# A change to a kernel

A Trainium2 kernel in Tile. Each change is traced through the code before it is run; then its result is given, and at the end why.

## The inputs

The reference program's inputs, by name, type and shape:

~~~text
x: float32 [8, 192, 64, 64]
L0_conv_w1: float32 [24, 192]
L0_conv_b1: float32 [24]
L0_conv_a1: float32 [1]
L0_conv_w2: float32 [24, 192]
L0_conv_b2: float32 [24]
L0_conv_a2: float32 [1]
L0_conv_wa: float32 [192, 192]
L0_conv_ba: float32 [192]
L0_conv_aa: float32 [1]
L1_conv_m0: float32 [192, 3, 1]
L1_conv_m1: float32 [192, 3, 3]
L1_conv_m2: float32 [192, 3, 3]
L1_conv_m3: float32 [192, 1, 3]
L1_conv_b0: float32 [192, 3, 1]
L1_conv_b1: float32 [192, 3, 1]
L1_conv_b2: float32 [192, 3, 1]
L1_conv_b3: float32 [192, 1, 1]
L1_conv_f0: float32 [192, 3, 1]
L1_conv_f1: float32 [192, 3, 1]
L1_conv_f2: float32 [192, 3, 1]
~~~

## The kernel

This version passes the check below. Parts that the changes do not touch are left out, as marked.

~~~python
from collections import deque
from contextlib import ExitStack
import concourse.bass as bass
import concourse.tile as tile
from concourse import mybir
from concourse.masks import make_identity
from concourse._compat import with_exitstack
F32 = mybir.dt.float32
AF = mybir.ActivationFunctionType
ALU = mybir.AluOpType
AX = mybir.AxisListType
PSUM = bass.MemoryType.PSUM
@with_exitstack
def kernel_body(
    ctx: ExitStack,
# ... lines 16 to 24 left out
    ba: bass.AP,
# ... lines 26 to 30 left out
    c0: bass.AP,
    c1: bass.AP,
    c2: bass.AP,
    c3: bass.AP,
    f0: bass.AP,
    f1: bass.AP,
    f2: bass.AP,
    out: bass.AP,
):
    nc = tc.nc
    B, C, H, W = x.shape
    N = H * W
    CR = w1t.shape[1]
    F = 512
    NB = N // F
    NC = NB // 2
    R = C // 3
    STEPS = 16
    IMG = NB * STEPS
    LEAD = STEPS + 6
# ... lines 51 to 59 stand in the diff
    dens = ctx.enter_context(tc.tile_pool(name="dens", bufs=1))
    ps_sc = ctx.enter_context(tc.tile_pool(name="ps_sc", bufs=1, space=PSUM))
    ps_mx = ctx.enter_context(tc.tile_pool(name="ps_mx", bufs=1, space=PSUM))
    ps_acc = ctx.enter_context(tc.tile_pool(name="ps_acc", bufs=1, space=PSUM))
    ps_m = ctx.enter_context(tc.tile_pool(name="ps_m", bufs=1, space=PSUM))
    ctx.enter_context(tc.manual_schedule())
    def load(t, b, c):
        for s in range(2):
# ... lines 68 to 74 stand in the diff
        load(t, b, c)
        xi[what, b, c] = t
    def leave(b, c, what):
        free["xi"] += 1
        xi.pop((what, b, c))
    visit(0, 0, "st")
    visit(0, 1, "st")
    ident = const.tile([128, 128], F32, name="ident")
    make_identity(nc, ident)
    gavg = const.tile([128, 128], F32, name="gavg")
    gq = gavg.rearrange("p (s a b) -> p s a b", s=2, b=2)
    idq = ident.rearrange("p (s a b) -> p s a b", s=2, b=2)
    gs = const.tile([128, R // 2], F32, name="gs")
    nc.vector.tensor_tensor(gs, idq[:, 0, :, 0], idq[:, 0, :, 1], ALU.add)
    nc.vector.tensor_tensor(gs, gs, idq[:, 1, :, 0], ALU.add)
    nc.vector.tensor_tensor(gs, gs, idq[:, 1, :, 1], ALU.add)
    nc.vector.tensor_scalar(gs, gs, 0.25, None, ALU.mult)
    for s in range(2):
        for i in range(2):
            nc.vector.tensor_copy(gq[:, s, :, i], gs)
    slope = const.tile([128, 3], F32, name="slope")
    for i, a in enumerate((a1, a2, aa)):
        nc.scalar.dma_start(out=slope[:, i : i + 1], in_=a.partition_broadcast(128))
    nslope = const.tile([128, 3], F32, name="nslope")
    nc.vector.tensor_scalar(nslope, slope, -1.0, None, ALU.mult)
    w1r = const.tile([128, 3, 128], F32, name="w1r")
    w2r = const.tile([128, 3, 128], F32, name="w2r")
    wa_sb = const.tile([128, 3, C], F32, name="wa_sb")
    bq = const.tile([128, 2], F32, name="bq")
    bk = const.tile([128, 2], F32, name="bk")
    ba_row = const.tile([128, C], F32, name="ba_row")
    one_row = const.tile([128, 128], F32, name="one_row")
    for t in (w1r, w2r, bq, ba_row, one_row):
        nc.vector.memset(t, 0.0)
    nc.vector.memset(one_row[0:1], 1.0)
    nc.vector.memset(one_row[R : R + 1], 1.0)
    nc.vector.tensor_reduce(out=bk[:, 0:1], in_=ident[:, CR::32], axis=AX.X, op=ALU.add)
    for k in range(4):
        nc.scalar.dma_start(out=bq[32 * k : 32 * k + CR, 0:1], in_=b1.unsqueeze(1))
        nc.scalar.dma_start(out=bk[32 * k : 32 * k + CR, 0:1], in_=b2.unsqueeze(1))
    for t in (bq, bk):
        nc.vector.tensor_scalar(t[:, 1:2], t[:, 0:1], -1.0, None, ALU.mult)
    st = dens.tile([128, 6 * CR + 4 * C], F32, tag="z", name="stage")
    s1 = st[:, 0 : 3 * CR].rearrange("p (g o) -> p g o", g=3)
    s2 = st[:, 3 * CR : 6 * CR].rearrange("p (g o) -> p g o", g=3)
    sa = st[:, 6 * CR : 6 * CR + 3 * C].rearrange("p (g o) -> p g o", g=3)
    sb = st[:, 6 * CR + 3 * C :]
    for s in range(2):
        p = slice(R * s, R * s + R)
# ... lines 124 to 126 left out
        nc.scalar.dma_start(out=sb[R * s : R * s + 1], in_=ba.unsqueeze(0))
    for k in range(4):
        at = slice(32 * k, 32 * k + CR)
        nc.vector.tensor_copy(w1r[:, :, at], s1)
        p = slice(R * (k % 2), R * (k % 2) + R)
        nc.vector.tensor_copy(w2r[p, :, at], s2[p])
    for g in range(3):
        nc.vector.tensor_copy(
            wa_sb[:, g, :].rearrange("p (h r) -> p h r", h=3),
            sa[:, g, :].rearrange("p (r h) -> p h r", h=3),
        )
    for s in range(2):
        p = slice(R * s, R * s + 1)
        nc.vector.tensor_copy(
            ba_row[p].rearrange("p (h r) -> p h r", h=3),
            sb[p].rearrange("p (r h) -> p h r", h=3),
        )
    negmax = const.tile([128, 4, 128], F32, name="negmax")
    nc.gpsimd.memset(negmax, 0.0)
    mm = const.tile([128, 3, 24], F32, name="mm")
    cb = const.tile([128, 3, 10], F32, name="cb")
    ff = const.tile([128, 3, 9], F32, name="ff")
    for src, dst, at, n in (
        (m0, mm, 0, 3), (m1, mm, 3, 9), (m2, mm, 12, 9), (m3, mm, 21, 3),
        (c0, cb, 0, 3), (c1, cb, 3, 3), (c2, cb, 6, 3), (c3, cb, 9, 1),
        (f0, ff, 0, 3), (f1, ff, 3, 3), (f2, ff, 6, 3),
    ):
        for s in range(2):
            nc.scalar.dma_start(
                out=dst[R * s : R * s + R, :, at : at + n],
                in_=src.rearrange("(r g) i j -> r g (i j)", g=3),
            )
    wsp = const.tile([128, 3, 24], F32, name="wsp")
    tf = const.tile([128, 3, 9], F32, name="tf")
    la = const.tile([128, 3, 3], F32, name="la")
    lb = const.tile([128, 3, 3], F32, name="lb")
    lc = const.tile([128, 3, 9], F32, name="lc")
    sp = dens.tile([128, 6, 3, 24], F32, tag="s", name="sp")
    e = sp[:, 0]
    nc.vector.scalar_tensor_tensor(e, mm, -1.0, mm, ALU.mult, ALU.max)
    nc.scalar.activation(e, e, AF.Exp, scale=-1.0)
    d = sp[:, 1]
    nc.vector.tensor_scalar(d, e, 2.0, None, ALU.add)
    nc.vector.reciprocal(d, d)
    s = sp[:, 2]
    nc.vector.tensor_tensor(s, e, d, ALU.mult)
    z = sp[:, 3]
    nc.vector.tensor_tensor(z, s, s, ALU.mult)
    p = sp[:, 4]
    nc.vector.tensor_scalar(p, z, 1.0 / 15.0, None, ALU.mult)
    for k in (13.0, 11.0, 9.0, 7.0, 5.0, 3.0):
        nc.vector.scalar_tensor_tensor(p, p, 1.0 / k, z, ALU.add, ALU.mult)
    nc.vector.scalar_tensor_tensor(p, p, 1.0, s, ALU.add, ALU.mult)
    nc.vector.tensor_scalar(d, mm, 0.0, None, ALU.max)
    nc.vector.scalar_tensor_tensor(wsp, p, 2.0, d, ALU.mult, ALU.add)
    nc.scalar.activation(tf, ff, AF.Tanh)
    q = sp[:, 5, :, 0:3]
    nc.vector.tensor_copy(lb, cb[:, :, 3:6])
    for j in range(3):
        w1j = wsp[:, :, 3 + j : 12 : 3]
        nc.vector.tensor_tensor(
            lc[:, :, j::3], w1j, tf[:, :, j : j + 1].to_broadcast([128, 3, 3]), ALU.mult
        )
        nc.vector.tensor_tensor(
            q, w1j, cb[:, :, j : j + 1].to_broadcast([128, 3, 3]), ALU.mult
        )
        nc.vector.tensor_tensor(lb, lb, q, ALU.add)
        dst = q if j else la
        nc.vector.tensor_tensor(
            dst, w1j, wsp[:, :, j : j + 1].to_broadcast([128, 3, 3]), ALU.mult
# ... lines 197 to 208 stand in the diff
    late = []
    def job(parts, first=False):
        (jobs.appendleft if first else jobs.append)(parts)
    def request(kind, fn):
        loads.append((kind, fn))
    def run_due(t):
        todo = due.get(t, [])
        i = 0
# ... lines 217 to 223 stand in the diff
        now[0] = t
        run_due(t)
        while jobs and guest[0] <= t:
            parts = jobs.popleft()
            guest[0] = t + parts[-1][0]
            for k, fn, cost in parts:
                at(t + k, fn, cost)
            run_due(t)
        held = set()
        for kind, fn in list(loads):
            if free[kind] > 0 and kind not in held:
                loads.remove((kind, fn))
# ... lines 236 to 249 stand in the diff
    norms = {}
    def norm_stat(key, k, src):
        if key not in stats:
            stats[key] = small.tile(
                [128, 24, 6], F32, tag="st", bufs=3, name=f"st_{key[0]}_{key[1]}"
            )
        nc.vector.bn_stats(stats[key][:, k, :], src)
    def norm_end(key, n, t, then=None):
        nm = f"{key[0]}_{key[1]}"
        cell = {}
        def first():
            mv = cell["mv"] = small.tile([128, 2], F32, tag="mv", name=f"mv_{nm}")
            nc.vector.bn_aggr(mv, stats.pop(key)[:, 0:n, :])
            pm = cell["pm"] = ps_m.tile([128, 2, F], F32, tag="m", name=f"pm_{nm}")
            nc.tensor.matmul(pm[:, 0, 0:2], lhsT=gavg, rhs=mv, start=True, stop=True)
        def second():
            mv, pm = cell["mv"], cell["pm"]
            res = cell["res"] = small.tile([128, 2], F32, tag="nrm", bufs=4, name=f"nrm_{nm}")
            nc.vector.tensor_copy(res, pm[:, 0, 0:2])
            dv = small.tile([128, 2], F32, tag="dv", name=f"dv_{nm}")
            nc.vector.tensor_tensor(dv[:, 0:1], mv[:, 0:1], res[:, 0:1], ALU.subtract)
            nc.vector.tensor_tensor(dv[:, 0:1], dv[:, 0:1], dv[:, 0:1], ALU.mult)
            nc.vector.tensor_copy(dv[:, 1:2], dv[:, 0:1])
            nc.tensor.matmul(pm[:, 1, 0:2], lhsT=gavg, rhs=dv, start=True, stop=True)
        def third():
            res, pm = cell["res"], cell["pm"]
            ve = cell["ve"] = small.tile([128, 1], F32, tag="ve", name=f"ve_{nm}")
            nc.vector.tensor_tensor(ve, res[:, 1:2], pm[:, 1, 0:1], ALU.add)
            nc.vector.tensor_scalar(ve, ve, 1e-5, None, ALU.add)
            sq = cell["sq"] = small.tile([128, 1], F32, tag="sq", name=f"sq_{nm}")
            nc.scalar.activation(sq, ve, AF.Sqrt)
            at(now[0] + 1, fourth, 1.0)
        def fourth():
            res, ve, sq = cell["res"], cell["ve"], cell["sq"]
            rq = small.tile([128, 1], F32, tag="rq", name=f"rq_{nm}")
            nc.vector.reciprocal(rq, sq)
            nc.vector.tensor_tensor(rq, rq, ve, ALU.mult)
            nc.vector.tensor_tensor(rq, rq, sq, ALU.add)
            nc.vector.tensor_scalar(rq, rq, 0.5, None, ALU.mult)
# ... lines 289 to 308 stand in the diff
    def prelu(dst, src, nm, bias, nslope):
        n = 1
        for k in src.shape[1:]:
            n *= k
        parts = []
        for i in range(2):
            u = work.tile([128, 768], F32, tag=f"pr{i}", name=f"pr{i}_{nm}")
            parts.append(u)
        for u, sign, k in zip(parts, (1.0, -1.0), (0, 1)):
            u = u[bias[1], 0:n] if bias else u[:, 0:n]
            if len(src.shape) == 3:
                u = u.rearrange("p (a n) -> p a n", a=src.shape[1])
            if bias:
                nc.scalar.activation(
                    u, src, AF.Relu, bias=bias[0][bias[1], k : k + 1], scale=sign
                )
            else:
                nc.scalar.activation(u, src, AF.Relu, scale=sign)
        def last():
            for i, d in enumerate(dst):
                m = n // len(dst)
                a, c_ = (
                    u[bias[1] if bias else slice(0, 128), m * i : m * i + m] for u in parts
                )
                if len(d.shape) == 3:
                    a, c_ = (u.rearrange("p (a n) -> p a n", a=d.shape[1]) for u in (a, c_))
                nc.vector.scalar_tensor_tensor(d, c_, nslope, a, ALU.mult, ALU.add)
        return last
    def keys(b, c, what, done=None):
        t = xi[what, b, c]
        cell = {}
        def begin():
            if b not in kt:
                kt[b] = kpool.tile([128, N // 4], F32, tag="k", name=f"k_{b}")
# ... lines 343 to 354 stand in the diff
        job([(0, begin, 0.0), (1, lambda: cell["last"](), 0.7)])
    def queries(b, c, what, done=None):
        t = xi[what, b, c]
# ... lines 358 to 370 stand in the diff
            if done:
# ... lines 372 to 378 stand in the diff
            (0, begin, 0.0), (1, lambda: cell[0](), 0.7), (1, lambda: half(1), 0.0),
            (2, lambda: cell[1](), 0.7),
        ])
    def values(b, c, i, what, done=None):
        t = xi[what, b, c]
        cell = {}
        def begin():
            if (b, c) not in vt:
                v = vt[b, c] = vpool.tile([128, 2, 4, C + 1], F32, tag="v", name=f"v_{b}_{c}")
                nc.gpsimd.memset(v[:, :, :, C : C + 1], 1.0)
            v = vt[b, c]
            pv = ps_m.tile([128, 2, F], F32, tag="m", name=f"pv_{b}_{c}_{i}")
            for j in range(2):
                k = 2 * i + j
                for g in range(4):
                    for s in range(2):
                        p = slice(R * s, R * s + R)
# ... lines 396 to 402 stand in the diff
                [v[:, s, 2 * i : 2 * i + 2, 0:C] for s in range(2)],
                pv[:, :, 0 : 2 * C], f"v_{b}_{c}_{i}", None, nslope[:, 2:3],
            )
            if done:
                done()
        job([(0, begin, 0.0), (1, lambda: cell["last"](), 1.1)])
    rowmax = {}
    def tile_of(q, n, j):
        a = (n % 2) * 256 + (j % 2) * 128
        return q[:, j // 2, a : a + 128]
    def max_step(m):
        b, n, i = m // IMG, m % IMG // STEPS, m % STEPS
        if b >= B:
            return
        if i == 0:
            rowmax[b, n] = small.tile([128, 4, 4], F32, tag="rm", bufs=3, name=f"rm_{b}_{n}")
        j, k = divmod(i, 4)
        sc = ps_mx.tile([128, 2, F], F32, tag="mx", name=f"mx_{b}_{n}_{i}")
        for s in range(2):
            g = 2 * (k % 2) + s
            r = slice(32 * g, 32 * g + CR)
            u = (k // 2) * F
            nc.tensor.matmul(
                sc[:, s, :], lhsT=tile_of(qt[b, n // 2], n, j)[r], rhs=kt[b][r, u : u + F],
# ... lines 427 to 433 left out
    def max_end(b, n):
        rm = small.tile([128, 4], F32, tag="rn", name=f"rn_{b}_{n}")
        nm = negmax
        cell = {}
        def collect():
            nc.vector.tensor_reduce(
                out=rm, in_=rowmax.pop((b, n)), axis=AX.X, op=ALU.max, negate=True
            )
            nc.vector.tensor_copy(nm[:, :, CR::32], rm.unsqueeze(2).to_broadcast([128, 4, 4]))
        def turn():
            pt = cell["pt"] = ps_m.tile([128, 2, F], F32, tag="m", name=f"pt_{b}_{n}")
            for t in range(4):
                nc.tensor.transpose(pt[:, 0, t * 128 : (t + 1) * 128], nm[:, t, :], ident)
        def add():
            u = (n % 2) * 256
            q = qt[b, n // 2][:, :, u : u + 256]
            nc.vector.tensor_tensor(
                q, q, cell["pt"][:, 0, :].rearrange("p (s t) -> p s t", s=2), ALU.add
            )
        def begin():
            collect()
            job([(0, turn, 0.0), (1, add, 0.7)], first=True)
        at(now[0], begin, 0.4)
    ex = {}
    acc = {}
    xc = {}
# ... lines 460 to 466 stand in the diff
            r = slice(32 * g, 32 * g + CR + 1)
            k = (p // 2) * 128
            nc.tensor.matmul(
                sc[:, s, :], lhsT=kt[b][r, k : k + 128], rhs=qt[b, n // 2][r, :, u : u + 256],
                start=True, stop=True,
            )
        return lambda: nc.scalar.activation(e, sc, AF.Exp)
    def attend(t):
        b, n, p = t // IMG, t % IMG // STEPS, t % STEPS
        if p == 0:
            acc[b, n] = ps_acc.tile([128, 4, 256], F32, tag="acc", name=f"acc_{b}_{n}")
        a, e = acc[b, n], ex.pop(t)
        v = vt[b, 2 * (p // 8) + p % 2]
        for s in range(2):
            for j in range(4):
                nc.tensor.matmul(
                    a[:, j, 0 : C + 1], lhsT=e[:, s, j * 128 : j * 128 + 128],
                    rhs=v[:, s, p // 2 % 4, :],
                    start=p == 0 and s == 0 and j % 2 == 0, stop=p == STEPS - 1 and s == 1,
# ... lines 486 to 489 left out
    def finish(b, n, t):
        a = acc.pop((b, n))
        rc = small.tile([128, 4], F32, tag="rc", name=f"rc_{b}_{n}")
        o = work.tile([128, 2, 3, 2, R], F32, tag="o", name=f"o_{b}_{n}")
        cell = {}
        def evacuate():
            nc.vector.reciprocal(rc, a[:, :, C])
            for j in range(4):
                dst = o[:, j % 2, :, j // 2, :]
                src = a[:, j, 0:C].rearrange("p (g r) -> p g r", g=3)
                if j % 2:
                    nc.vector.tensor_scalar(dst, src, rc[:, j : j + 1], None, ALU.mult)
                else:
                    nc.scalar.activation(dst, src, AF.Copy, scale=rc[:, j : j + 1])
        def turn():
            po = cell["po"] = ps_m.tile([128, 4, 256], F32, tag="m", name=f"po_{b}_{n}")
            for k in range(2):
                for g in range(3):
                    nc.tensor.transpose(
# ... lines 509 to 648 stand in the diff
            for g in range(3):
                at(now[0] + 3 + 2 * g, lambda g=g: stat(g), 0.7)
        def stat(g):
            norm_stat((b, 0), 3 * c + g, xi["st", b, c][:, g, :])
            if g == 2:
                leave(b, c, "st")
                then()
        at(t, lambda: request("xi", begin))
    def use(b, c, what, t, k, q, v):
        left = [k + q + 2 * v]
        def done():
            left[0] -= 1
            if not left[0]:
# ... lines 662 to 669 stand in the diff
            if q:
                queries(b, c, what, done)
            if v:
                for i in range(2):
                    values(b, c, i, what, done)
        at(t, lambda: request("xi", begin))
    def prepare(b, t):
        seen = []
# ... lines 678 to 687 stand in the diff
            use(b, c, "v", t + 112 + 6 * (c - 2), 0, 0, 1)
# ... lines 689 to 701 stand in the diff
        for g in range(3):
            norm_stat((0, 0), 3 * c + g, xi["st", 0, c][:, g, :])
        leave(0, c, "st")
    def settle():
# ... lines 706 to 712 stand in the diff
        settle()
    for m in range(LEAD):
        max_step(m)
        settle()
# ... lines 717 to 723 stand in the diff
        b = t // IMG
        if t % IMG == 0:
            within(b, t)
            if b + 1 < B:
                prepare(b + 1, t)
        now[0] = t
        run = scores(t + 1) if t + 1 < last else None
        max_step(t + LEAD)
        if run:
            run()
# ... lines 734 to 740 stand in the diff
    import numpy as _np
    import concourse.bacc as _bacc
    import concourse.tile as _tile
    from concourse import mybir as _mybir
    from concourse.bass_utils import run_bass_kernel_spmd as _run
    given = [
        ("x", inputs["x"]),
        ("w1t", inputs["L0_conv_w1"].T),
        ("b1", inputs["L0_conv_b1"]),
        ("a1", inputs["L0_conv_a1"]),
        ("w2t", inputs["L0_conv_w2"].T),
        ("b2", inputs["L0_conv_b2"]),
        ("a2", inputs["L0_conv_a2"]),
        ("wat", inputs["L0_conv_wa"].T),
        ("ba", inputs["L0_conv_ba"]),
        ("aa", inputs["L0_conv_aa"]),
    ]
    for name in ("m0", "m1", "m2", "m3", "b0", "b1", "b2", "b3", "f0", "f1", "f2"):
        given.append((f"den_{name}", inputs[f"L1_conv_{name}"]))
    nc = _bacc.Bacc("TRN2", target_bir_lowering=False, num_devices=1)
    arrays, args = {}, []
    for name, a in given:
        a = _np.ascontiguousarray(a)
        arrays[f"in_{name}_dram"] = a
        args.append(nc.dram_tensor(f"in_{name}_dram", a.shape, _mybir.dt.from_np(a.dtype), kind="ExternalInput").ap())
    shape, dtype = (inputs["x"].shape, "float32")
    dt = _mybir.dt.from_np(_np.dtype(dtype))
    args.append(nc.dram_tensor("out_0_dram", shape, dt, kind="ExternalOutput").ap())
# ... lines 769 to 772 left out
~~~

## The check

Each version is built for the chip and then run in the instruction-level simulator with its race detector on. The run must end, and the outputs must be finite and agree with the reference within bounds. A version can fail by a data race, a semaphore race, a deadlock, NaN or inf, wrong values, a read of memory that it has not written, or a refusal by the build. The simulator fills memory that was never written with NaN and refuses most reads of bytes that still belong to an earlier tile. Tile gives a tile its slot at its first write; tiles of one tag take their slots in the order in which the code first writes them, while other ready work may be reordered; a deadlock over slots is found when the kernel is built.

## Change 1, to the kernel above

~~~diff
--- before.py
+++ after.py
@@ -51,9 +51,10 @@
     xv = x.rearrange("b (r g) y z -> b r g (y z)", g=3)
     ov = out.rearrange("b (r g) y z -> b r g (y z)", g=3)
     const = ctx.enter_context(tc.tile_pool(name="const", bufs=1))
-    xpool = ctx.enter_context(tc.tile_pool(name="xpool", bufs=NC + 1))
+    xpool = ctx.enter_context(tc.tile_pool(name="xpool", bufs=3))
     xin = ctx.enter_context(tc.tile_pool(name="xin", bufs=2))
     vpool = ctx.enter_context(tc.tile_pool(name="vpool", bufs=NC + 2))
+    fold = ctx.enter_context(tc.tile_pool(name="fold", bufs=1))
     kpool = ctx.enter_context(tc.tile_pool(name="kpool", bufs=2))
     work = ctx.enter_context(tc.tile_pool(name="work", bufs=1))
     small = ctx.enter_context(tc.tile_pool(name="small", bufs=2))
@@ -68,7 +69,7 @@
             at = s * N // 2 + c * F
             nc.sync.dma_start(out=t[R * s : R * s + R], in_=xv[b, :, :, at : at + F])
     xi = {}
-    free = {"xi": 2, "xc": NC + 1, "z": 1}
+    free = {"xi": 2, "xc": 3, "z": 1}
     def visit(b, c, what):
         free["xi"] -= 1
         t = xin.tile([128, 3, F], F32, tag="xi", name=f"xi_{what}_{b}_{c}")
@@ -197,12 +198,21 @@
         )
         if j:
             nc.vector.tensor_tensor(la, la, q, ALU.add)
+    wx = const.tile([128, 3, 2, 3], F32, name="wx")
+    bx = const.tile([128, 2, 3, 2, 3], F32, name="bx")
+    nc.vector.tensor_copy(wx[:, :, 0, :], wsp[:, :, 0:3])
+    nc.vector.tensor_copy(wx[:, :, 1, :], la)
+    for i, k in enumerate((-0.5, 0.5)):
+        nc.vector.scalar_tensor_tensor(
+            bx[:, i, :, 0, :], wsp[:, :, 0:3], k, cb[:, :, 0:3], ALU.mult, ALU.add
+        )
+        nc.vector.scalar_tensor_tensor(bx[:, i, :, 1, :], la, k, lb, ALU.mult, ALU.add)
     due = {}
     now = [0]
     def at(t, fn, cost=0.0):
         due.setdefault(max(t, now[0]), []).append((fn, cost))
-    backlog = deque()
-    credit = [0.0]
+    credit = {"DVE": 0.0, "ACT": 0.0}
+    units = deque()
     jobs = deque()
     guest = [0]
     loads = deque()
@@ -217,7 +227,7 @@
         while i < len(todo):
             fn, cost = todo[i]
             fn()
-            credit[0] -= cost
+            credit["DVE"] -= cost
             i += 1
         due.pop(t, None)
     def work_off(t, rate):
@@ -236,14 +246,7 @@
                 fn()
             else:
                 held.add(kind)
-        credit[0] = min(credit[0] + rate, 2 * rate)
-        while backlog and credit[0] > 0:
-            fn, cost, kind = backlog[0]
-            if kind and not free[kind]:
-                break
-            backlog.popleft()
-            fn()
-            credit[0] -= cost
+        density_step(t, rate)
         while late:
             late.pop(0)()
     stats = {}
@@ -289,20 +292,66 @@
             nc.vector.reciprocal(res[:, 1:2], rq)
             norms[key] = res
             if key[1] == 1:
-                sh = small.tile([128, 2], F32, tag="sh", name=f"sh_{nm}")
+                nmr = small.tile([128, 1], F32, tag="nmr", name=f"nmr_{nm}")
                 nc.vector.scalar_tensor_tensor(
-                    sh[:, 0:1], rq, 0.5, res[:, 0:1], ALU.mult, ALU.add
-                )
-                nc.vector.scalar_tensor_tensor(
-                    sh[:, 1:2], rq, -0.5, res[:, 0:1], ALU.mult, ALU.add
-                )
-                norms[key] = res, sh
+                    nmr, res[:, 0:1], -1.0, res[:, 1:2], ALU.mult, ALU.mult
+                )
+                wn = small.tile([128, 3, 2, 3], F32, tag="wn", name=f"wn_{nm}")
+                nc.vector.tensor_scalar(wn, wx, res[:, 1:2], None, ALU.mult)
+                bn = small.tile([128, 2, 3, 2, 3], F32, tag="bn", name=f"bn_{nm}")
+                for i in range(2):
+                    nc.vector.scalar_tensor_tensor(
+                        bn[:, i].rearrange("p a b c -> p (a b c)"),
+                        wx.rearrange("p a b c -> p (a b c)"), nmr,
+                        bx[:, i].rearrange("p a b c -> p (a b c)"), ALU.mult, ALU.add,
+                    )
+                norms[key] = wn, bn
             if then:
                 then()
         at(t, lambda: job([(0, first, 0.4), (1, second, 0.8), (2, third, 0.4)]))
-    def normalise(b, c, what):
-        t, res = xi[what, b, c], norms[b, 0]
-        nc.gpsimd.tensor_scalar(t, t, res[:, 0:1], res[:, 1:2], ALU.subtract, ALU.mult)
+    wf = {}
+    def weights(b, then):
+        res = norms[b, 0]
+        cell = {}
+        def scale():
+            for k, src, n in (("q", w1r, 2), ("k", w2r, 1), ("v", wa_sb, 1)):
+                d = wf[k, b] = fold.tile(
+                    [128, 3, src.shape[2]], F32, tag=f"w{k}", bufs=n, name=f"w{k}_{b}"
+                )
+                nc.scalar.activation(d, src, AF.Copy, scale=res[:, 1:2])
+            mb = cell["mb"] = fold.tile([128, 128], F32, tag="mb", name=f"mb_{b}")
+            nc.vector.tensor_copy(mb, res[:, 0:1].to_broadcast([128, 128]))
+        def products():
+            pf = cell["pf"] = ps_m.tile([128, 2, F], F32, tag="m", name=f"pf_{b}")
+            p = slice(0, R)
+            for g in range(3):
+                nc.tensor.matmul(
+                    pf[:, 0, 0:2], lhsT=wf["q", b][p, g, :], rhs=res[p, 0:2],
+                    start=g == 0, stop=g == 2,
+                )
+            for g in range(3):
+                nc.tensor.matmul(
+                    pf[:, 0, 2:4], lhsT=wf["k", b][:, g, :], rhs=res[:, 0:2],
+                    start=g == 0, stop=g == 2,
+                )
+            for g in range(3):
+                nc.tensor.matmul(
+                    pf[:, 1, 0:C], lhsT=cell["mb"][p], rhs=wf["v", b][p, g, :],
+                    start=g == 0, stop=g == 2,
+                )
+        def offsets():
+            pf = cell["pf"]
+            for k, src, at_, n in (("bq", bq, 0, 2), ("bk", bk, 2, 1)):
+                d = wf[k, b] = fold.tile([128, 2], F32, tag=k, bufs=n, name=f"{k}_{b}")
+                nc.vector.tensor_tensor(
+                    d[:, 0:1], src[:, 0:1], pf[:, 0, at_ : at_ + 1], ALU.subtract
+                )
+                nc.vector.tensor_scalar(d[:, 1:2], d[:, 0:1], -1.0, None, ALU.mult)
+            d = wf["ba", b] = fold.tile([128, C], F32, tag="ba", name=f"ba_{b}")
+            nc.vector.tensor_tensor(d, ba_row, pf[:, 1, 0:C], ALU.subtract)
+            then()
+        at(now[0], scale, 0.3)
+        at(now[0] + 1, lambda: job([(0, products, 0.0), (1, offsets, 1.0)]))
     kt = {}
     vt = {}
     qt = {}
@@ -343,12 +392,12 @@
             pk = ps_m.tile([128, 2, F], F32, tag="m", name=f"pk_{b}_{c}")
             for g in range(3):
                 nc.tensor.matmul(
-                    pk[:, 0, :], lhsT=w2r[:, g, :], rhs=t[:, g, :], start=g == 0, stop=g == 2
+                    pk[:, 0, :], lhsT=wf["k", b][:, g, :], rhs=t[:, g, :], start=g == 0, stop=g == 2
                 )
             p = slice(64 * (c % 2), 64 * (c % 2) + 64)
             u = (c // 2) * F
             cell["last"] = prelu(
-                [kt[b][p, u : u + F]], pk[p, 0, :], f"k_{b}_{c}", (bk, p), nslope[p, 1:2]
+                [kt[b][p, u : u + F]], pk[p, 0, :], f"k_{b}_{c}", (wf["bk", b], p), nslope[p, 1:2]
             )
             if done:
                 done()
@@ -358,13 +407,13 @@
         every = slice(0, 128)
         cell = {}
         def begin():
-            q = qt[b, c] = work.tile([128, 2, F], F32, tag="q", bufs=3, name=f"q_{b}_{c}")
+            q = qt[b, c] = work.tile([128, 2, F], F32, tag="q", bufs=2, name=f"q_{b}_{c}")
             pq = cell["pq"] = ps_m.tile([128, 2, F], F32, tag="m", name=f"pq_{b}_{c}")
             for g in range(3):
                 for s in range(2):
                     p = slice(R * s, R * s + R)
                     nc.tensor.matmul(
-                        pq[:, s, :], lhsT=w1r[p, g, :], rhs=t[p, g, :],
+                        pq[:, s, :], lhsT=wf["q", b][p, g, :], rhs=t[p, g, :],
                         start=g == 0, stop=g == 2,
                     )
             half(0)
@@ -372,7 +421,7 @@
                 done()
         def half(s):
             cell[s] = prelu(
-                [qt[b, c][:, s, :]], cell["pq"][:, s, :], f"q_{b}_{c}_{s}", (bq, every),
+                [qt[b, c][:, s, :]], cell["pq"][:, s, :], f"q_{b}_{c}_{s}", (wf["bq", b], every),
                 nslope[:, 0:1],
             )
         job([
@@ -396,7 +445,7 @@
                         nc.tensor.matmul(
                             pv[:, s, j * C : j * C + C],
                             lhsT=t[p, g, k * 128 : k * 128 + 128] if g < 3 else one_row[p],
-                            rhs=wa_sb[p, g, :] if g < 3 else ba_row[p],
+                            rhs=wf["v", b][p, g, :] if g < 3 else wf["ba", b][p],
                             start=g == 0, stop=g == 3,
                         )
             cell["last"] = prelu(
@@ -460,7 +509,7 @@
     def scores(t):
         b, n, p = t // IMG, t % IMG // STEPS, t % STEPS
         sc = ps_sc.tile([128, 2, F], F32, tag="sc", name=f"sc_{b}_{n}_{p}")
-        e = ex[t] = work.tile([128, 2, F], F32, tag="e", bufs=3, name=f"e_{b}_{n}_{p}")
+        e = ex[t] = work.tile([128, 2, F], F32, tag="e", bufs=2, name=f"e_{b}_{n}_{p}")
         u = (n % 2) * 256
         for s in range(2):
             g = 2 * (p % 2) + s
@@ -509,140 +558,201 @@
                         po[:, g, k * 128 : k * 128 + 128],
                         o[:, k, g].rearrange("p s r -> p (s r)"), ident,
                     )
-        u = slice((n % 2) * 256, (n % 2) * 256 + 256)
+        u = slice((n % 4) * 256, (n % 4) * 256 + 256)
         def residual():
-            xcc = xc[b, n // 2]
+            xcc = xc[b, n // 4]
             nc.vector.tensor_tensor(xcc[:, :, u], xcc[:, :, u], cell["po"][:, 0:3, :], ALU.add)
             at(now[0] + 1, stat, 1.3)
         def stat():
             for g in range(3):
-                norm_stat((b, 1), 3 * n + g, xc[b, n // 2][:, g, u])
+                norm_stat((b, 1), 3 * n + g, xc[b, n // 4][:, g, u])
             if n == NB - 1:
                 norm_end((b, 1), 3 * NB, now[0] + 1, lambda: density(b))
         def begin():
-            if (b, n // 2) in xc:
+            if (b, n // 4) in xc:
                 job([(0, turn, 0.0), (1, residual, 1.0)])
             else:
                 at(now[0] + 1, begin)
         late.append(evacuate)
         at(t + 1, begin, 1.0)
-    STT = 1.215
+    ACT_RATE = 2.6
+    COST = {"DVE": 1.22, "ACT": 1.23, "TANH": 1.05}
+    pools = {"l": [], "t": []}
+    for kind, n in (("l", 8), ("t", 6)):
+        for i in range(n):
+            buf = dens.tile([128, 2 * F], F32, tag=f"{kind}{i}", name=f"d{kind}{i}")
+            pools[kind].append(buf)
+    zs = {}
+    class Unit:
+        def __init__(self, b, c, g, s):
+            self.key = b, c, g, s
+            self.at = {}
+            self.buf = {}
+            self.todo = {"DVE": deque(), "ACT": deque()}
+            self.left = {"l": 6, "t": 9}
+            self.held = {"l": 0, "t": 0}
+            add = self.add
+            for i in range(3):
+                add("ACT", ("t", 0, i), [], self.tanh0, makes="t")
+                add("ACT", ("l", 1, i), [], self.linear, makes="l")
+            for i in range(3):
+                for j in range(3):
+                    add(
+                        "DVE", ("mix", i, j), [("t", 0, j), ("l", 1, i)], self.mix,
+                        frees=("t", 0, j) if i == 2 else None,
+                    )
+                add("ACT", ("t", 1, i), [("mix", i, 2)], self.tanh, makes="t")
+            for i in range(3):
+                add("DVE", ("gate", 1, i), [("t", 1, i)], self.gate, frees=("t", 1, i))
+            for i in range(3):
+                add("ACT", ("l", 2, i), [("gate", 1, 0)], self.scaled, makes="l")
+                for j in (1, 2):
+                    add("DVE", ("add", 2, i, j), [("gate", 1, j), ("l", 2, i)], self.more)
+                add("ACT", ("t", 2, i), [("add", 2, i, 2)], self.tanh, makes="t")
+            for i in range(3):
+                add("DVE", ("gate", 2, i), [("t", 2, i)], self.gate, frees=("t", 2, i))
+            add("ACT", ("l", 3, 0), [("gate", 2, 0)], self.scaled, makes="z")
+            for j in (1, 2):
+                add("DVE", ("add", 3, 0, j), [("gate", 2, j), ("l", 3, 0)], self.more)
+        def add(self, eng, name, after, fn, makes=None, frees=None):
+            self.todo[eng].append((name, after, fn, makes, frees))
+        def name(self, k):
+            return "_".join(str(i) for i in (*k, *self.key))
+        def take(self, k, kind):
+            if kind == "z":
+                b, c, g, s = self.key
+                if s == 0:
+                    free["z"] -= 1
+                    zs[b, c, g] = dens.tile([128, 2, 2 * F], F32, tag="z", name=f"z_{b}_{c}_{g}")
+                self.buf[k] = zs[b, c, g][:, s, :]
+            else:
+                self.left[kind] -= 1
+                self.held[kind] += 1
+                self.buf[k] = pools[kind].pop(0)
+        def give(self, k):
+            self.held[k[0]] -= 1
+            pools[k[0]].append(self.buf[k])
+        def src(self):
+            b, c, g, s = self.key
+            return xc[b, c][:, g, :]
+        def tanh0(self, k):
+            b, c, g, s = self.key
+            wn, bn = norms[b, 1]
+            i = k[2]
+            nc.scalar.activation(
+                self.buf[k], self.src(), AF.Tanh, bias=bn[:, s, g, 0, i : i + 1],
+                scale=wn[:, g, 0, i : i + 1],
+            )
+        def linear(self, k):
+            b, c, g, s = self.key
+            wn, bn = norms[b, 1]
+            i = k[2]
+            nc.scalar.activation(
+                self.buf[k], self.src(), AF.Identity, bias=bn[:, s, g, 1, i : i + 1],
+                scale=wn[:, g, 1, i : i + 1],
+            )
+        def tanh(self, k):
+            nc.scalar.activation(self.buf[k], self.buf["l", k[1], k[2]], AF.Tanh)
+        def scaled(self, k):
+            g = self.key[2]
+            n, i = k[1], k[2]
+            w = 3 + 9 * (n - 1) + 3 * i
+            nc.scalar.activation(
+                self.buf[k], self.buf["l", n - 1, 0], AF.Identity,
+                bias=cb[:, g, 3 * n + i : 3 * n + i + 1], scale=wsp[:, g, w : w + 1],
+            )
+        def stt(self, dst, src, factor):
+            nc.vector.scalar_tensor_tensor(dst, src, factor, dst, ALU.mult, ALU.add)
+        def mix(self, k):
+            g, i, j = self.key[2], k[1], k[2]
+            self.stt(self.buf["l", 1, i], self.buf["t", 0, j], lc[:, g, 3 * i + j : 3 * i + j + 1])
+        def gate(self, k):
+            g, n, i = self.key[2], k[1], k[2]
+            f = 3 * n + i
+            self.stt(self.buf["l", n, i], self.buf["t", n, i], tf[:, g, f : f + 1])
+        def more(self, k):
+            g, n, i, j = self.key[2], *k[1:]
+            w = 3 + 9 * (n - 1) + 3 * i + j
+            self.stt(self.buf["l", n, i], self.buf["l", n - 1, j], wsp[:, g, w : w + 1])
+            if (n, i, j) == (2, 2, 2):
+                for q in range(3):
+                    self.give(("l", 1, q))
+            if (n, j) == (3, 2):
+                for q in range(3):
+                    self.give(("l", 2, q))
+                b, c, g, s = self.key
+                if s == 1:
+                    ending(b, c, g)
+        def may(self, kind, older):
+            if kind == "z":
+                return free["z"] > 0 or self.key[3] == 1
+            spare = len(pools[kind])
+            for u in older:
+                spare -= min(u.left[kind], {"l": 6, "t": max(0, 3 - u.held["t"])}[kind])
+            return spare > 0
+        def step(self, eng, t, older):
+            todo = self.todo[eng]
+            while todo and credit[eng] > 0:
+                name, after, fn, makes, frees = todo[0]
+                if any(self.at.get(a, t) >= t for a in after if eng == "ACT" or a[0] in "lt"):
+                    return
+                if makes and not self.may(makes, older):
+                    return
+                todo.popleft()
+                if makes:
+                    self.take(name, makes)
+                fn(name)
+                self.at[name] = t
+                if frees:
+                    self.give(frees)
+                credit[eng] -= COST["TANH" if name[0] == "t" and name[1] else eng]
+    def density_step(t, rate):
+        credit["DVE"] = min(credit["DVE"] + rate, 2 * rate)
+        credit["ACT"] = min(credit["ACT"] + ACT_RATE, 2 * ACT_RATE)
+        for eng in ("ACT", "DVE"):
+            for n in range(min(3, len(units))):
+                units[n].step(eng, t, list(units)[:n])
+        while units and not units[0].todo["DVE"]:
+            units.popleft()
     def density(b):
-        chunk = {}
-        def unit(c, g):
-            nm = f"{b}_{c}_{g}"
-            cell = {}
-            def shift():
-                res, sh = norms[b, 1]
-                xs = cell["x"] = dens.tile([128, 2, F], F32, tag="xs", bufs=2, name=f"xs_{nm}")
-                for i in range(2):
-                    nc.gpsimd.tensor_scalar(
-                        xs[:, i, :], xc[b, c][:, g, :], sh[:, i : i + 1], res[:, 1:2],
-                        ALU.subtract, ALU.mult,
-                    )
-            def tanh(k, i):
-                t = dens.tile([128, 2, F], F32, tag="th", bufs=6, name=f"t{k}_{nm}_{i}")
-                if k == 0:
-                    nc.scalar.activation(
-                        t, cell["x"], AF.Tanh, bias=cb[:, g, i : i + 1], scale=wsp[:, g, i : i + 1]
-                    )
-                else:
-                    nc.scalar.activation(t, cell[k, i], AF.Tanh)
-                cell["t", k, i] = t
-            def linear(i):
-                l = dens.tile([128, 2, F], F32, tag="lg", bufs=6, name=f"l1_{nm}_{i}")
-                nc.scalar.activation(
-                    l, cell["x"], AF.Identity, bias=lb[:, g, i : i + 1], scale=la[:, g, i : i + 1]
-                )
-                cell[1, i] = l
-            def scaled(k, i):
-                if k == 3:
-                    if g == 0:
-                        free["z"] -= 1
-                        chunk["z"] = dens.tile([128, 3, 2, F], F32, tag="z", name=f"z_{b}_{c}")
-                    l = chunk["z"][:, g]
-                else:
-                    l = dens.tile([128, 2, F], F32, tag="lg", bufs=6, name=f"l{k}_{nm}_{i}")
-                w = 3 + 9 * (k - 1) + 3 * i
-                nc.scalar.activation(
-                    l, cell[k - 1, 0], AF.Identity,
-                    bias=cb[:, g, 3 * k + i : 3 * k + i + 1], scale=wsp[:, g, w : w + 1],
-                )
-                cell[k, i] = l
-            def mixed(i, j):
-                nc.vector.scalar_tensor_tensor(
-                    cell[1, i], cell["t", 0, j], lc[:, g, 3 * i + j : 3 * i + j + 1], cell[1, i],
-                    ALU.mult, ALU.add,
-                )
-            def added(k, i, j):
-                w = 3 + 9 * (k - 1) + 3 * i + j
-                nc.vector.scalar_tensor_tensor(
-                    cell[k, i], cell[k - 1, j], wsp[:, g, w : w + 1], cell[k, i],
-                    ALU.mult, ALU.add,
-                )
-            def gated(k, i):
-                f = 3 * k + i
-                nc.vector.scalar_tensor_tensor(
-                    cell[k, i], cell["t", k, i], tf[:, g, f : f + 1], cell[k, i],
-                    ALU.mult, ALU.add,
-                )
-            def act(fn, *a):
-                return (lambda: fn(*a)), 0.0, "z" if fn is scaled and a == (3, 0) and g == 0 else None
-            def dve(fn, *a):
-                return (lambda: fn(*a)), STT, None
-            opening = [[act(tanh, 0, i), act(linear, i)] for i in range(3)]
-            def body(nxt):
-                ahead = nxt["opening"] if nxt else [[], [], []]
-                todo = [act(nxt["shift"])] if nxt else []
-                for i in range(3):
-                    todo += [dve(mixed, i, j) for j in range(3)] + [act(tanh, 1, i)]
-                for i in range(3):
-                    todo += [dve(gated, 1, i), act(scaled, 2, i)]
-                for i in range(3):
-                    todo += [dve(added, 2, i, 1), dve(added, 2, i, 2), act(tanh, 2, i)]
-                    if i == 1:
-                        todo += ahead[0]
-                todo += [dve(gated, 2, 0), act(scaled, 3, 0), *ahead[1]]
-                todo += [dve(gated, 2, 1), dve(gated, 2, 2), *ahead[2]]
-                todo += [dve(added, 3, 0, 1), dve(added, 3, 0, 2)]
-                return todo
-            return {"shift": shift, "opening": opening, "body": body}
-        def ending(c):
-            t = now[0]
-            z = chunk["z"]
-            s = dens.tile([128, 3, F], F32, tag="s", name=f"s_{b}_{c}")
-            def total():
-                nc.gpsimd.tensor_tensor(s, z[:, :, 0, :], z[:, :, 1, :], ALU.add)
-            def signs():
-                nc.scalar.activation(s, s, AF.Sign, scale=-1.0)
-                for i in range(2):
-                    nc.gpsimd.tensor_tensor(z[:, :, i, :], z[:, :, i, :], s, ALU.mult)
-            def sigmoids():
-                nc.scalar.activation(z, z, AF.Sigmoid)
-                nc.gpsimd.tensor_tensor(s, z[:, :, 1, :], z[:, :, 0, :], ALU.subtract)
-                free["z"] += 1
-            def size():
-                nc.scalar.activation(s, s, AF.Abs)
-            def store():
-                xcc = xc.pop((b, c))
+        for c in range(2):
+            for g in range(3):
+                for s in range(2):
+                    units.append(Unit(b, c, g, s))
+    def ending(b, c, g):
+        t = now[0]
+        z = zs.pop((b, c, g))
+        nm = f"{b}_{c}_{g}"
+        s = dens.tile([128, 2 * F], F32, tag="s", name=f"s_{nm}")
+        def total():
+            nc.gpsimd.tensor_tensor(s, z[:, 0, :], z[:, 1, :], ALU.add)
+        def signs():
+            nc.scalar.activation(s, s, AF.Sign, scale=-1.0)
+            nc.gpsimd.tensor_tensor(
+                z, z, s.unsqueeze(1).to_broadcast([128, 2, 2 * F]), ALU.mult
+            )
+        def sigmoids():
+            nc.scalar.activation(z, z, AF.Sigmoid)
+            nc.gpsimd.tensor_tensor(s, z[:, 1, :], z[:, 0, :], ALU.subtract)
+            free["z"] += 1
+        def size():
+            nc.scalar.activation(s, s, AF.Abs)
+        def store():
+            x_ = xc[b, c][:, g, :]
+            nc.vector.scalar_tensor_tensor(x_, s, 1e-6, x_, ALU.max, ALU.add)
+            for i in range(2):
+                k = i * N // 2 + c * 2 * F
+                nc.sync.dma_start(
+                    out=ov[b, :, g, k : k + 2 * F], in_=x_[R * i : R * i + R]
+                )
+            if g == 2:
+                xc.pop((b, c))
                 free["xc"] += 1
-                nc.vector.scalar_tensor_tensor(xcc, s, 1e-6, xcc, ALU.max, ALU.add)
-                for i in range(2):
-                    k = i * N // 2 + c * F
-                    nc.sync.dma_start(out=ov[b, :, :, k : k + F], in_=xcc[R * i : R * i + R])
-            at(t + 1, total)
-            at(t + 3, signs)
-            at(t + 7, sigmoids)
-            at(t + 10, size)
-            at(t + 11, store, 1.75)
-        units = [unit(c, g) for c in range(NC) for g in range(3)]
-        units[0]["shift"]()
-        for part in units[0]["opening"]:
-            backlog.extend(part)
-        for k, u in enumerate(units):
-            backlog.extend(u["body"](units[k + 1] if k + 1 < len(units) else None))
-            if k % 3 == 2:
-                backlog.append((lambda c=k // 3: ending(c), 0.0, None))
+        at(t + 1, total)
+        at(t + 2, signs)
+        at(t + 4, sigmoids)
+        at(t + 6, size)
+        at(t + 7, store, 1.3)
     def look(b, c, t, then):
         def begin():
             visit(b, c, "st")
@@ -662,8 +772,7 @@
                 leave(b, c, what)
         def begin():
             visit(b, c, what)
-            at(now[0] + 3, lambda: normalise(b, c, what))
-            at(now[0] + 8, work)
+            at(now[0] + 4, work)
         def work():
             if k:
                 keys(b, c, what, done)
@@ -678,10 +787,11 @@
         def then():
             seen.append(0)
             if len(seen) == NC:
-                norm_end((b, 0), 3 * NC, now[0] + 1, normed)
+                norm_end((b, 0), 3 * NC, now[0] + 1, lambda: weights(b, normed))
         def normed():
             for c in range(NC):
-                use(b, c, "kv", max(now[0], t + 56 + 12 * c), 1, c == 0, c < 2)
+                use(b, c, "kv", max(now[0], t + 56 + 12 * c), 1, 0, c < 2)
+            use(b, 0, "q", t + 97, 0, 1, 0)
         for c in range(NC):
             look(b, c, t + 4 + 12 * c, then)
         for c in (2, 3):
@@ -689,13 +799,14 @@
     def within(b, t):
         for c in range(1, NC):
             use(b, c, "q", t + 32 * (c - 1), 0, 1, 0)
-        for c in range(NC):
+        for c in range(2):
             def fetch(c=c):
                 free["xc"] -= 1
-                t = xpool.tile([128, 3, F], F32, tag="xc", name=f"xc_{b}_{c}")
-                load(t, b, c)
-                xc[b, c] = t
-            at(t + 32 * c + 9, lambda fetch=fetch: request("xc", fetch))
+                t = xpool.tile([128, 3, 2, F], F32, tag="xc", name=f"xc_{b}_{c}")
+                for i in range(2):
+                    load(t[:, :, i, :], b, 2 * c + i)
+                xc[b, c] = t.rearrange("p g a n -> p g (a n)")
+            at(t + 64 * c + 6, lambda fetch=fetch: request("xc", fetch))
     for c in range(NC):
         if c >= 2:
             visit(0, c, "st")
@@ -706,7 +817,7 @@
         while jobs or any(k <= now[0] + 8 for k in due):
             work_off(now[0], 0.0)
             now[0] += 1
-    norm_end((0, 0), 3 * NC, 0)
+    norm_end((0, 0), 3 * NC, 0, lambda: weights(0, lambda: None))
     settle()
     for c in range(NC):
         use(0, c, "kv", now[0], 1, c == 0, 1)
@@ -717,7 +828,7 @@
     assert not due and not loads
     now[0] = 0
     guest[0] = 0
-    RATE = 4.4
+    RATE = 4.5
     last = B * IMG
     scores(0)()
     for t in range(last):
@@ -734,7 +845,7 @@
         attend(t)
         work_off(t, RATE - 1.215)
     t = last
-    while due or backlog or jobs or loads:
+    while due or units or jobs or loads:
         work_off(t, RATE)
         t += 1
 def kernel(**inputs):
~~~

### Trace

1. Hunks in order.
- xpool bufs 3 and free["xc"] 3; new pool fold.
- New const tiles wx [128,3,2,3], bx [128,2,3,2,3].
- backlog replaced by units and a per-engine credit; work_off calls density_step.
- fourth: small tags nmr, wn, bn. normalise removed. weights added: fold tags wq (bufs 2), wk, wv, mb, bq (2), bk, ba; PSUM pf on ps_m tag m.
- keys, queries, values read wf; q bufs 3→2; e bufs 3→2.
- finish: xc indexed n//4.
- density rewritten: 8 l and 6 t buffers of [128,1024], z [128,2,1024], s [128,1024]; ending per (c,g).
- use, prepare, within, prologue: timings, separate "q" visit, xc [128,3,2,F], RATE.

2. Shapes. `R = C // 3` with two halves on 128 partitions gives R=64, C=192. `p // 8` in attend reaches vt chunks 0..3, so NC=4, NB=8, N=4096, IMG=128.

3. Does SBUF fit? Per partition in KiB:
- xpool 30→36 (+6).
- q 12→8 and e 12→8 (−8).
- dens before: xs 8, th 24, lg 24, z 12, s 6 = 74. After: l 32, t 24, z 8, s 4 = 68 (−6). stage with CR below 32 is under 4 KiB and sp is 1.7, both below their tag sizes.
- fold: wq 3, wk 1.5, wv 2.25, mb 0.5, ba 0.75, bq/bk up to 0.2, about 8.2.
- wx, bx, nmr, wn, bn add about 0.7.
Net growth is near 1 KiB. The visible rest is xin 12, vpool 36, kpool 8, pr 6, o 3, const about 11, small about 3, giving a total near 200 against about 208 usable. It fits.

4. PSUM in products. pf[:,0] is bank 0 and pf[:,1] is bank 1. The q group (columns 0:2, g=0..2) ends before the k group's `start=g == 0`. The Trainium skill, "PSUM — Partial Sum Buffer", says a start clears bits and not data, so columns 0:2 keep their sum. It also warns that writes from different row tiles into one bank collide. The q group uses rows 0–63 and the k group rows 0–127, both starting at row 0 and overlapping in the array. The v group, rows 0–63, goes to bank 1. No pair with disjoint row tiles shares a bank, though mixed K sizes in bank 0 remain a small risk.

5. Fold arithmetic. W·((x−m)·r) = (W·r)x − (W·r)m.
- q: column 0 of the product is Σ wf·mean over rows 0–63. gavg makes res equal on both halves, so one half suffices.
- k: w2r is zero outside its half, so the 128-row sum is right per output column. At the padding columns wf is 0 and `bk` keeps its 1.
- v: mb has the mean in every column, so every output partition holds Σ mean·wv. `d = ba_row − pf` is nonzero on all rows, but `one_row[p]` is 1 only on rows 0 and R, so a single row counts.
Each written region is read only after its write: pf columns 0, 2 and 0:C.

6. Density arithmetic. The old shift is (x − (m ± 0.5·rq))·r = xn ∓ 0.5 with r = 1/rq, so index 0 is −0.5, matching `enumerate((-0.5, 0.5))`. The new form has scale wn = wx·r and bias wx·(−m·r) + bx. lb and la are complete before bx is written. The 4-D and 5-D views of wn and bn are contiguous or flattened; the bx slices have 2 free dims.

7. wf slot order. weights(1) runs near t≈55 of image 0. wk, wv, bk, ba and mb have one slot; their readers for b=0 all ran in the prologue (`1, c == 0, 1`). For b≥1 the "v" uses sit at t+112 and t+118, plus 4, long before the next scale at about t+128+55. wq of image b is read by within's last query (requested t+64) after wq of b+1 is written, and bufs 2 covers that. bq follows the same pattern.

8. q with bufs 2. q_c is released after its last scores, emitted at t=32c+30. q_{c+2} is requested at 32(c+1) and written at least 4 steps later (t≥36 for c=0), after the release. It is needed by max_step for n=2(c+2), at m=64, t=42. The window runs from job start 36 to 38, a slack of about 4 steps for xi and job queue delays. q(b+1,0) is requested at 97 and worked at 101; q(b,2) was released at 94; it is needed at m=128, t=106. Competing loads are looks at 28 and 40 and kv at 92 and 112. With two xi slots, the look at 28 leaves by about 37 and the look at 16 has left, so the query at 32 gets a slot. The kv use for c=3 at 92 works at 96 with one job, and the query at 97 takes the second slot. The query for c=3 at 64 competes with kv at 56 (three jobs, 60–63) and is needed at t=74. These windows are met on the printed timings.

9. e with bufs 2. At step t, exp(t+1) is emitted before attend(t), with e_t and e_{t+1} live. e_{t+1} takes e_{t−1}'s slot, whose readers were emitted in step t−1. No cycle forms.

10. xc. `t[R*s:R*s+R]` on `t[:, :, i, :]` loads columns c·1024 + i·512 per half. Block n covers columns n·256 of each half, so chunk n//4, offset (n%4)·256: n=5 gives chunk 1, 256:512, global 1280. The store uses `k = i*N//2 + c*2*F`, the same layout. Live tiles are (b,0), (b,1) and (b+1,0) at t+6; (b+1,1) waits on free["xc"], which the store at g==2 releases. finish retries until xc exists. Density needs no xc slot, so it progresses. Its DVE work is 12 units × 23 × 1.22 ≈ 337 at about 2.5 per step, so chunk 0 ends near step 75–90, a little after the request at 70. The residual for n=4, due about 81, may be delayed. o (bufs 1) is rewritten at the next evacuate, about step 96, and its reader turn must be emitted before then. The ACT load is 6 units × about 18.6 / 2.6 = 43 steps. The margin holds but is thin.

11. Pool buffers. Each l and t tile is one tile reused, so emission order gives the dependencies. A buffer is given only after its last reader is emitted:
- t(0,j) at mix i==2.
- l(1,·) at more (2,2,2). scaled(2,i) reading l(1,0) precedes it, since add(2,2,·) requires ("l",2,2).
- l(2,·) after add(3,0,2).
gate(1,j) writes l(1,j), and scaled waits for gate(1,0), so it reads the gated value. tanh(1,i) precedes gate through ("t",1,i). In `may`, the oldest unit needs 6 l; younger units see spare = pool − older.left, so the reserve holds. For t, at most 3 are needed, reserved by `3 - held`. The oldest unit needs t(1,0) and t(1,1) while holding three t(0,·), since these are freed only at i==2. If a younger unit holds the other 3, ACT blocks on t(1,0), but DVE mixes i=1 and i=2 depend only on t(0,·) and l(1,·), so they free them. No stall results.

12. z and s. s==1 reaching scaled(3) before s==0 would raise a KeyError. The older unit steps first on both engines and holds the reserve, so it leads, unless it is blocked on free["z"] while the younger arrives, where `may` returns True for s==1. Then `zs[b,c,g]` is missing. The block lasts until sigmoids, 4 steps after the previous ending. The younger unit's six l allocations need l buffers: the older holds only l(2,·), 3, after giving l(1,·), leaving 5. The younger holds 3 and may take 2 of l(2,·). ("l",2,2) blocks, and its in-order queue cannot reach z. The 8-buffer pool closes the case. The next ending's total comes after the earlier store, since two units need 46 DVE operations.

13. Weighing. No fault is certain on the printed lines. The open risks are the q timing windows, the delayed xc against o, and mixed K sizes in bank 0 of pf. The riskiest new access is `zs[b, c, g][:, s, :]` for s==1, closed by `spare > 0` with 8 l buffers. The version is expected to pass.

Verdict before the run: it passes the check (chance of passing: 62 in 100).

### Result

The version passed the check.

## Why change 1 passed

A near version deadlocked:

~~~text
DeadlockException: Deadlock detected!
Tile v_1_2_3193 (needed by I-3194, InstMemset from kernel.py::437) is waiting for a slot of tag 'v' of pool 'vpool' (bufs=6); all of that tag's slots are held by v_0_0_355, v_0_1_415, v_0_2_475, v_0_3_535, v_1_0_2027, v_1_1_2327.
Tile pr0_q_0_3_1_2213 (needed by I-2215, InstActivation from kernel.py::371) is waiting for a slot of tag 'pr0' of pool 'work' (bufs=1); all of that tag's slots are held by pr0_q_0_3_0_2188.
Tile q_0_3_2180 (needed by I-2212, InstTensorScalarPtr from kernel.py::384) is waiting for a slot of tag 'q' of pool 'work' (bufs=2); all of that tag's slots are held by q_0_2_1424, q_1_0_1973.
[cut]
~~~

From that version to this one:

~~~diff
--- before.py
+++ after.py
@@ -791,5 +791,6 @@
         def normed():
             for c in range(NC):
-                use(b, c, "kv", max(now[0], t + 56 + 12 * c), 1, c == 0, c < 2)
+                use(b, c, "kv", max(now[0], t + 56 + 12 * c), 1, 0, c < 2)
+            use(b, 0, "q", t + 97, 0, 1, 0)
         for c in range(NC):
             look(b, c, t + 4 + 12 * c, then)
~~~

The tightest place is tag `q`, cut to `bufs=2`. The deciding rule comes from the check: a tile takes its slot at its first write, and a slot deadlock is found at build time. A third live `q` tile therefore waits for the last reader of another.

In image 0, q_0_2 is last read by `scores(t + 1)` emitted at step 94. q_0_3 is requested at 64 and first read by `max_step(t + LEAD)` at step 74. Both slots are taken until 94. `use(b, 0, "q", t + 97, 0, 1, 0)` delays q_1_0 to step 101 or later, ahead of its first read, m=128 at step 106.

The near version passed `c == 0` to the use at `t + 56`, so q_1_0 took a slot first. The message shows q_0_3_2180 waiting on q_0_2_1424 and q_1_0_1973. q_1_0 has no last reader until image 1. q_0_2's last scores are written after the `max_step` matmuls that need q_0_3; this is likely the cycle, as the message does not spell it out. pr0_q_0_3_0_2188 stays held because its reader is likely the blocked I-2212. v_1_2_3193 waits for a `v` tile of image 0 to be released, at the earliest v_0_0, last read by `attend` at step 118.

The original kernel has the same `c == 0` line; `bufs=3` protected it. The near version's deadlock arose at build time, so no program reached a chip.

The trace in hindsight. Step 8 decided it: release at 94, work at 101, need at 106. Step 13 listed this window as open but ranked the `zs` access above it.

Step 3 is false in "a total near 200": its own terms sum to about 208 (36+12+36+8.2+8+25+3+68+11+0.7), so the fit was tight. Step 8 is false in "kv at 92 and 112": 112 is a "v" use.

Step 10's "about 2.5 per step" was a guess. The pass settles the SBUF fit, the `q` windows and `xc` against `o`. Mixed K sizes in bank 0 of `pf` on a chip: not run.

To carry over. When a change lowers `bufs` of a tag in a kernel whose steps are placed by hand, list each tile's first write and last read by step, including tiles prepared early for the next image. Check that the live count stays within the new `bufs`.
